# A change to a kernel

A Trainium2 kernel in raw Bass. Each change is traced through the code before it is run; then its result is given, and at the end why.

## The inputs

From the reference program:

~~~python
kernel_name = 'mk_gnn_ffn_d2_gnn_r16_70a71f'
~~~

The reference program's inputs, by name, type and shape:

~~~text
x: float32 [6250, 256]
src: int32 [100000]
dst: int32 [100000]
edge_attr_64: float32 [100000, 64]
L0_gnn_u: float32 [64, 128]
L0_gnn_W1: float32 [448, 512]
L0_gnn_b1: float32 [512]
L0_gnn_W2: float32 [512, 256]
L0_gnn_b2: float32 [256]
L0_ffn_Wr: float32 [256, 8]
L0_ffn_br: float32 [8]
L0_ffn_W1: float32 [8, 256, 512]
L0_ffn_b1: float32 [8, 512]
L0_ffn_W2: float32 [8, 512, 256]
L0_ffn_b2: float32 [8, 256]
L0_ffn_gamma: float32 [256]
L0_ffn_beta: float32 [256]
L1_gnn_W: float32 [256, 256]
L1_ffn_gate_w: float32 [256, 8]
L1_ffn_gate_b: float32 [8]
L1_ffn_w1: float32 [8, 256, 1024]
L1_ffn_b1: float32 [8, 1024]
L1_ffn_w2: float32 [8, 1024, 256]
L1_ffn_b2: float32 [8, 256]
~~~

## The kernel

This version passes the check below. Parts that the changes do not touch are left out, as marked.

~~~python
import concourse.bass as bass
from concourse import mybir
from contextlib import ExitStack
NODES, EDGES, D, DE, DG = 6250, 100000, 256, 64, 128
P = 125
T, ET = NODES // P, EDGES // P
GT = 2
G, N = T // GT, GT * P
EB = 10
B = ET // EB
K = 5
HID0, HID1, HID2 = 512, 512, 1024
E, CAP = 8, 977
SLOTS = 1000
ST = SLOTS // P
HB = B // 2
CB = (4, 12, 8, 8, 8, 20, 12, 8)
CFIRST = tuple(sum(CB[:c]) for c in range(len(CB)))
CLAST = tuple(CFIRST[c] + CB[c] - 1 for c in range(len(CB)))
GA = 14
BR = 128
# ... lines 22 to 28 left out
ND = 5
DB = CFIRST[ND]
CAPS = (2, 3, 2, 2, 2)
RANGES = ((288, (0, 1), 0), (352, (2,), 0), (464, (3,), 0), (304, (4,), 0), (304, (4,), 304))
# ... lines 33 to 39 left out
KS = TB * sum(STEP_TILES[:-1])
# ... lines 41 to 47 left out
NB = NODES + 128
IW = 128 + E
FIRST_OF_RANGE = tuple(min(r for r in range(len(RANGES)) if c in RANGES[r][1]) for c in range(ND))
MADD = tuple((r, c) for r in range(len(RANGES)) for c in RANGES[r][1])
WP = GA // 2
# ... lines 53 to 59 stand in the diff
ZHALF = 7
ROW_PARTS = (slice(0, 120), slice(120, P))
PW = 16 * len(ROW_PARTS)
CT = ET // G
ZSEM = (0, 1, 2, 2, 3, 3, 4, 4)
HW = EB // 2
MEAN, RSTD, PROB = range(D, D + 3)
XW = D + 3
EPS = 1e-5
# ... lines 69 to 73 left out
    def __init__(self, sem=None):
        self.sem, self.base, self.k = sem, 0, 0
    def up(self):
        self.k += 1
        return 1
# ... lines 79 to 81 left out
    per = 0
# ... lines 83 to 85 left out
        per = steps.value() - had
# ... lines 87 to 103 left out
def build(nc, a, out):
    f32, f32r, bf16, i32, u32 = mybir.dt.float32, mybir.dt.float32r, mybir.dt.bfloat16, mybir.dt.int32, mybir.dt.uint32
    ALU, ACT, AX = mybir.AluOpType, mybir.ActivationFunctionType, mybir.AxisListType.X
    ctx = ExitStack()
    with ctx:
        def sb(name, shape, dt=f32):
            return ctx.enter_context(nc.sbuf_tensor(name, shape, dt))
# ... lines 111 to 116 left out
        def dram(name, rows, cols):
            return nc.dram_tensor(name, (rows, cols), f32, kind="Internal").ap()
# ... lines 119 to 124 left out
        tab_kept = dram("tab_kept", BR, 2 * ND * TB + ND)
        sorted_ends = nc.dram_tensor("sorted_ends", (BR, 2, KS), f32, kind="Internal").ap()
        x3_rows = dram("x3_rows", NODES, XW)
        x_area = area("x", [128, T * D])
        x = x_area[0:P, :].rearrange("p (t d) -> p t d", t=T)
        big = area("big", [128, T * D])
        mid = area("mid", [128, 10240])
        hT = area("hT", [128, 2, 8, N])
        xg_area = area("xg", [P, 2 * GT * D])
        xg = xg_area[:, :].rearrange("p (s t d) -> p s t d", s=2, t=GT)
# ... lines 135 to 150 stand in the diff
        ones = ones_all[0:P, :]
        iota_f = sb("lo_iota", [128, 2 * P])
        lo_iota = iota_f[0:P, :]
# ... lines 154 to 175 left out
        mv1 = sb("mv1", [P, T, 2])
        rstd1 = sb("rstd1", [P, T])
# ... lines 178 to 180 left out
        dis = sb("dis", [P, T])
# ... lines 182 to 201 left out
        ps = ctx.enter_context(nc.psum_tensor("ps", [128, 8, 512], f32))
        lo_near, hi_near, one_near = ps[:, 7, 256:256 + BR], ps[0:P, 7, 256 + BR:256 + BR + T], ps[0:P, 7, 256 + BR + T:257 + BR + T]
        def cut(area, rows, at, size):
            return area[0:rows, at:at + size], at + size
        rowb, o = cut(big, P, 0, 2 * EB * P)
        S, o = cut(big, P, o, 2 * EB * P)
# ... lines 208 to 210 left out
        S = S.rearrange("p (s t q) -> p s t q", s=2, t=EB)
# ... lines 212 to 239 left out
        node_hot, _ = cut(big, BR, o, 2 * GA * BR)
        rows2 = rows2.rearrange("p (s t d) -> p s t d", s=NS, t=GA)
        node_hot = node_hot.rearrange("p (s t q) -> p s t q", s=2, t=GA)
        ohl, o = cut(big, P, o, CT * P)
        ohh, o = cut(big, P, o, CT * T)
# ... lines 245 to 250 stand in the diff
        raw_i = mid[0:100, 7200:9200].bitcast(i32).rearrange("t (k c p) -> t k c p", k=2, c=8)
        raw_f = mid[0:100, 5200:7200].rearrange("t (k c p) -> t k c p", k=2, c=8)
        hits = [mid[0:P, (2 + k) * ET:(3 + k) * ET] for k in range(2)]
        agg = mid[0:BR, 0:TB * DE].rearrange("p (t d) -> p t d", t=TB)
        keep, o = cut(mid, BR, 3200, 2 * GA * NK)
# ... lines 256 to 264 left out
        def over(name, area, at, shape):
            return nc.alloc_sbuf_tensor_at(name, shape, f32r, offset=place[area] + 4 * at)
# ... lines 267 to 272 left out
        wB2_hi = over("wB2_hi", "mid", 6144, [128, 8, D])
        xB_hi = over("xB_hi", "mid", 8192, [128, 2, 2, N])
        xB_lo = over("xB_lo", "mid", 9192 + 24, [128, 2, 2, N])
        h0_whole = ends[:, 0:2 * 8 * N].rearrange("p (s m n) -> p s m n", s=2, m=8)
        h0_lo = over("h0_lo", "ends", 0, [128, 2, 8, N])
# ... lines 278 to 285 stand in the diff
        accT = big[:, 0:2 * NB].rearrange("p (c n) -> p c n", c=2)
        mg4 = mid[0:P, 0:4 * HW * D].rearrange("p (s t d) -> p s t d", s=4, t=HW)
        onto = mid[0:P, 5120:5120 + 4 * HW * WN].rearrange("p (s t q) -> p s t q", s=4, t=HW)
        adj = over("adj", "mid", 7040, [128, 2, 512])
        node_sel, o = cut(mid, BR, 8064, 2 * 5 * BR // 2)
# ... lines 291 to 294 left out
        for _, c in MADD:
# ... lines 296 to 302 left out
        kept_dst, o = cut(hT_flat, BR, o, KS)
# ... lines 304 to 308 left out
        kept_lo = xTg[:, :, :, :].rearrange("p a c n -> p (a c n)")[:, 0:KS]
        idx4 = idx_a[:, :, :].rearrange("p s (j k) -> p (s j) k", j=2)
        tab_in = ends[:, 2800:2800 + 2 * ND * TB + ND]
# ... lines 312 to 324 stand in the diff
        g50 = xg[:, :, :, :].rearrange("p s t d -> p (s t d)")[:, 0:16 * T].rearrange("p (k t) -> p k t", k=16)
        prob = row3[:, :, PROB - D]
        acc_gate = wk_area[0:P, 0:2 * T * E].rearrange("p (t c e) -> p t c e", t=T, c=2)
        x_gate = yb[:, :, :, :].rearrange("p s t d -> p (s t d)")[:, 0:T * E]
# ... lines 329 to 334 left out
        mean_part, o = cut(ends, P, o, T * E)
        in_row, o = cut(ends, P, o, T * E)
        tiles_before, o = cut(ends, P, o, T * E)
        expert_hot, o = cut(ends, P, o, T * E // 2)
        assert o <= KEPT
# ... lines 340 to 357 stand in the diff
        xT_lo = over("xT_lo", "x", 4000, [128, 2, 2, N])
        h_whole = x_area[:, 5000:5000 + 8 * N].rearrange("p (m n) -> p m n", m=8)
        w1_hi = [over("w1_hi0", "x", 7000, [128, 2, HID2]), over("w1_hi1", "big", XE, [128, 2, HID2])]
        w2_hi = [over("w2_hi0", "x", 7000 + 2 * HID2, [128, 8, D]), over("w2_hi1", "big", XE + 2 * HID2, [128, 8, D])]
        w1_lo = over("w1_lo", "mid", 0, [128, 2, 2, HID2])
# ... lines 363 to 372 left out
        h_v = h_rows.rearrange("(t p) d -> p t d", p=P)
        hp_v = h_parts[0:NODES, :].rearrange("(t p) d -> p t d", p=P)
        ns_v = [t[0:NODES, :].rearrange("(t p) d -> p t d", p=P) for t in node_sum]
        x3_v = x3_rows.rearrange("(t p) d -> p t d", p=P)
        s_dve, s_pool = sem("dve_steps"), sem("pool_steps")
        s_raw, s_x, s_wA, s_cst, s_wB, s_b2r = sem("raw_ends_in"), sem("x_in"), sem("wA_in"), sem("small_in"), sem("wB_in"), sem("b2rows_in")
# ... lines 379 to 393 left out
        s_v0, s_r0, s_x0 = sem("ln0_var"), sem("ln0_rstd"), sem("ln0_rows")
# ... lines 395 to 399 left out
        s_kept, s_back, s_xhi, s_xlo, s_hBhi, s_hBlo = sem("ends_kept"), sem("ends_back"), sem("xn_hi"), sem("xn_lo"), sem("ffn0_hidden_hi"), sem("ffn0_hidden_lo")
        s_hB, s_hBe, s_oB, s_oBe = sem("ffn0_hidden_in_psum"), sem("ffn0_hidden_in_sbuf"), sem("ffn0_out_in_psum"), sem("ffn0_out_read")
        s_vB, s_rB = sem("lnB_var"), sem("lnB_rstd")
        s_v2, s_r2, s_x2, s_t2, s_t2e = sem("ln2_var"), sem("ln2_rstd"), sem("ln2_rows"), sem("ln2_T_in_psum"), sem("ln2_T_in_sbuf")
        s_hm, s_hrow, s_hw = sem("h_in_psum"), sem("h_in_sbuf"), [sem(f"h_written{i}") for i in range(2)]
# ... lines 405 to 414 left out
        s_hot, s_from = sem("slot_onehots_set"), sem("slot_indices_set")
        s_xe, s_wE = [sem(f"slot_rows_in{i}") for i in range(2)], [sem(f"wE_in{i}") for i in range(2)]
# ... lines 417 to 428 left out
        s_hplo, HPLO = s_h1, 2 * G
        s_endk, ENDK = s_raw, 32
        s_tabs, TABS = s_t1, G
# ... lines 432 to 437 stand in the diff
        s_tp, TP = [s_bA, s_bAset], 1
        QN = E * ST // GT
        QE = ST // GT
# ... lines 441 to 450 left out
        def _(sp):
# ... lines 452 to 499 left out
            sp.dma_start(tab_kept, btab).then_inc(s_kept, 16)
            sp.wait_ge(s_kset, ND * TB)
            sp.dma_start(sorted_ends, kept).then_inc(s_endk, 16)
# ... lines 503 to 506 left out
            for k in range(2):
# ... lines 508 to 512 left out
                with nc.allow_non_contiguous_dma(reason="a bias as a column"):
                    sp.dma_start(bB1[:, 4 * k:4 * k + 4],
# ... lines 515 to 538 stand in the diff
            def load_parts():
                for r in range(len(RANGES)):
# ... lines 541 to 554 left out
                for k in range(K):
                    sp.dma_start(tab[:, s, k], ns_v[k][:, bass.ds(g * GT, GT), :]).then_inc(s_drow[s], 16)
# ... lines 557 to 562 stand in the diff
                    sp.wait_ge(s_mt[k], 16 * EB // K * B)
                in_turns(sp, steps, load_tables, G, 2, 3, 2)
# ... lines 565 to 584 left out
            with nc.allow_non_contiguous_dma(reason="three columns of the experts' rows"):
                for p in ROW_PARTS:
                    sp.dma_start(x3_v[p, :, D:XW], row3[p]).then_inc(s_prob, 16)
            for i in range(2):
                sp.wait_ge(s_rows[i], PW * ((G + 1 - i) // 2))
            for k in range(OUT_COPIES):
                n = slice(k * NODES // OUT_COPIES, (k + 1) * NODES // OUT_COPIES)
                sp.dma_start(out[n, :], x3_rows[n, 0:D]).then_inc(s_base, 16)
# ... lines 593 to 599 left out
                sp.wait_ge(s_sc[s], 16 * GT * QN // 2)
            sp.wait_ge(s_base, 16 * OUT_COPIES)
# ... lines 602 to 607 stand in the diff
                act.dma_start(sorted_z[0][:, j * GA * RW:(j + 1) * GA * RW], z[:, 0:GA * RW]).then_inc(s_zreg[ZSEM[0]], 16)
            def low_column(b):
                c, k, n = chunk_of(b), b % NV, slice(b * EB, (b + 1) * EB)
                if b == CFIRST[c]:
# ... lines 612 to 617 left out
                act.activation(to_row[k], pos[:, n], ACT.Copy).then_inc(s_col, 1)
# ... lines 619 to 624 left out
            with nc.allow_non_contiguous_dma(reason="biases and u[0] as columns"):
                act.dma_start(b1A[:, :], a["L0_gnn_b1"].rearrange("(c p) -> p c", p=128)).then_inc(s_cst, 16)
                act.dma_start(u0[:, :], a["L0_gnn_u"][0:1, :].rearrange("a p -> p a")).then_inc(s_cst, 16)
            act.dma_start(b2A[:, :], row("L0_gnn_b2")).then_inc(s_cst, 16)
            act.dma_start(wr[:, :, :], a["L0_ffn_Wr"].rearrange("(c p) e -> p c e", p=128)).then_inc(s_cst, 16)
            act.dma_start(rt[:, 0, :], a["L0_ffn_br"].rearrange("(a e) -> a e", a=1)).then_inc(s_cst, 16)
            act.dma_start(gamma[:, :], row("L0_ffn_gamma")).then_inc(s_cst, 16)
            act.dma_start(beta[:, :], row("L0_ffn_beta")).then_inc(s_cst, 16)
            act.dma_start(wG[:, :, :], a["L1_gnn_W"].rearrange("(c p) e -> p c e", p=128)).then_inc(s_cst, 16)
            act.dma_start(gw[:, :, :], a["L1_ffn_gate_w"].rearrange("(c p) e -> p c e", p=128)).then_inc(s_cst, 16)
            act.dma_start(gb[:, :], row("L1_ffn_gate_b")).then_inc(s_cst, 16)
            for b in range(NV, XH_AT):
                low_column(b)
# ... lines 638 to 643 stand in the diff
                i_ = act.activation(biasA[:, m:m + 1], ps[:, 5, m:m + 1], ACT.Identity, bias=b1A[:, m:m + 1])
            i_.then_inc(s_bAset, 1)
            act.wait_ge(s_bAset, 1)
            blocks = iter(range(XH_AT, B))
            def T0_copy(g, s):
                act.wait_ge(s_t0, g + 1)
                act.activation(xTg[:, s], ps[:, s, 0:2 * N].rearrange("p (c n) -> p c n", c=2), ACT.Copy).then_inc(s_t0e, 1)
# ... lines 651 to 733 left out
            def x_hi(g, s):
                if not (isinstance(g, int) and g < 2):
                    act.wait_ge(s_hB, g * 4 - 4)
                act.activation(xB_hi[:, s], xnT[:, :, bass.ds(g * N, N)], ACT.Copy).then_inc(s_xhi, 1)
            def T2_copy(g, s):
# ... lines 739 to 751 stand in the diff
                    act.wait_ge(s_hBe, g * 4 + (i + 1))
                    act.activation(h_hi[:, s, 2 * i:2 * i + 2, :], h0_whole[:, s, 2 * i:2 * i + 2, :], ACT.Copy).then_inc(s_hBhi, 1)
                if not (isinstance(g, int) and g < 2):
                    act.wait_ge(s_oB, g - 1)
                for i in range(4):
                    act.wait_ge(s_hB, g * 4 + (i + 1))
# ... lines 758 to 830 left out
            def copy_turn(r, i):
                for m in range(4):
# ... lines 833 to 840 left out
                    hb = r * 16 + i * 4 + m + 2
# ... lines 842 to 853 left out
            def msg_copy(b, s=None):
# ... lines 855 to 859 left out
                act.activation(ms[:, s].rearrange("p (h t) d -> p h (t d)", h=5), ps[0:P, 0:5, :], ACT.Copy).then_inc(s_mcp, 1)
            def acc_gate_copy(g, s=None):
                s = g % 2 if s is None else s
                act.wait_ge(s_accT, ACCT + g + 1)
                act.activation(acc_gate[:, bass.ds(g * GT, GT)], ps[0:P, 2 * s:2 * s + 2, 0:2 * IW].rearrange("p t (c n) -> p t c n", c=2)[:, :, :, 128:IW], ACT.Copy).then_inc(s_l3, 1)
            def gate_copy(g, s=None):
                s = g % 2 if s is None else s
# ... lines 867 to 873 stand in the diff
                act.wait_ge(s_accT, ACCT + 1)
                act.activation(gate_sum, ps[0:P, 5, 0:E], ACT.Copy)
                in_turns(act, Steps(), acc_gate_copy, G, 2, 1, 2)
            with act.Else():
# ... lines 878 to 885 left out
                act.activation(gate_sum, ps[0:P, 5, 0:E], ACT.Copy).then_inc(s_t3e, 1)
# ... lines 887 to 915 left out
            def expert(e, es=None):
                last = isinstance(e, int) and e == E - 1
# ... lines 918 to 938 left out
        def _(pool):
# ... lines 940 to 962 left out
            nc.gpsimd.tensor_scalar(spare[:, :], iota_i[0:P, 0:1], float(NODES), None, ALU.add).then_inc(s_const, 1)
            def put_rows(b, k, c):
# ... lines 965 to 967 left out
                for i in range(EB):
                    nc.gpsimd.indirect_dma_start(sorted_rows[c], bass.IndirectOffsetOnAxis(to_row[k][:, i:i + 1], 0), va[k][:, i, :], None).then_inc(s_put[k], 16)
            def put_blocks(c, first, last):
                with pool.Fori(first // NV, last // NV) as i:
                    for k in range(NV):
                        put_rows(i * NV + k, k, c)
# ... lines 974 to 988 stand in the diff
            nc.gpsimd.tensor_tensor(dis[:, :], deg[:, :], neg_half[:, :], ALU.pow).then_inc(s_pool, steps.up())
            pool.wait_ge(s_pool, steps.value())
            nc.gpsimd.tensor_tensor(dis[:, :], dis[:, :], has[:, :], ALU.mult).then_inc(s_dis, 1)
            def mlp_roots(g, s=None):
                s = g % 2 if s is None else s
                root(s_v1, s_r1, g + 1, rstd1[:, bass.ds(g * GT, GT)], var2[:, s, :])
            in_turns(pool, steps, mlp_roots, G, 0, 3, 2)
            def hidden0_lo(g, s, quarters):
                for i in quarters:
                    m = slice(2 * i, 2 * i + 2)
# ... lines 999 to 1006 stand in the diff
                if not (fixed and g == 0):
                    root(s_vB, s_rB, g, rstd[:, 1 - s, :], var[:, 1 - s, :])
# ... lines 1009 to 1012 left out
                if not (fixed and g == 0):
                    root(s_v2, s_r2, g, rstd2[:, 1 - s, :], var2[:, 1 - s, :])
            hidden0_lo(0, 0, range(4))
            in_turns(pool, steps, ffn0, G, 4, 3, 2)
            root(s_vB, s_rB, G, rstd[:, (G - 1) % 2, :], var[:, (G - 1) % 2, :])
            h_lo_part(G - 3)
# ... lines 1019 to 1029 stand in the diff
                for i in range(HW):
                    nc.gpsimd.indirect_dma_start(mg4[:, s, i, :], None, h_rows, bass.IndirectOffsetOnAxis(idx4[:, s, i:i + 1], 0)).then_inc(s_gk[s], 16)
            def gather(b, s):
# ... lines 1033 to 1036 left out
                for i in range(EB):
                    nc.gpsimd.indirect_dma_start(mg[:, s, i, :], None, h_rows, bass.IndirectOffsetOnAxis(idx_a[:, s, i:i + 1], 0)).then_inc(s_gk[2 * s + i // HW], 16)
# ... lines 1039 to 1050 left out
            def gate_logits(first, last):
# ... lines 1052 to 1057 left out
                def settle():
                    pool.wait_ge(s_pool, steps.value())
# ... lines 1060 to 1068 left out
                nc.gpsimd.tensor_tensor(y, y, a_token(dis[:, n]), ALU.mult).then_inc(s_pool, steps.up())
                nc.gpsimd.tensor_tensor(m, x_gate.rearrange("p (t e) -> p t e", t=T)[:, n, :], m, ALU.subtract).then_inc(s_pool, steps.up())
# ... lines 1071 to 1076 left out
            with pool.If_eq(pool.to_reg(pool.value_load(in_order[0:1, 0:1], min_val=0, max_val=1)), 1):
                in_turns(pool, steps, gather_in_order, NHB, 4, 4, 4)
                for first, last in GATE_BATCHES:
                    gate_logits(first, last)
# ... lines 1081 to 1086 stand in the diff
            for c in range(T // EB):
                pool.wait_ge(s_col64, COL64 + c + 1)
                if c >= 2:
                    pool.wait_ge(s_grk, c)
                nc.gpsimd.tensor_tensor(token_parts[:, c % 2, :, 0, :], hi_hot[:, c % 2],
                                        hi_iota[:, c * EB:(c + 1) * EB].unsqueeze(2).to_broadcast([P, EB, E * ST]), ALU.mult).then_inc(s_tp[1], 1)
            def hidden_lo(q, s):
                if not (isinstance(q, int) and q < 2):
                    pool.wait_ge(s_o5, q - 1)
                for i in range(4):
                    m = slice(2 * i, 2 * i + 2)
                    pool.wait_ge(s_hhi, q * 4 + (i + 1))
                    nc.gpsimd.tensor_tensor(h_lo[:, s, m, :], h_whole[:, m, :], h_hi[:, s, m, :].bitcast(f32), ALU.subtract).then_inc(s_hlo, 1)
            def scatter_results(q, es, j):
# ... lines 1101 to 1111 stand in the diff
                for j in range(QE):
                    q, s = e * QE + j, j % 2
# ... lines 1114 to 1123 left out
            for i in range(2):
                pool.wait_ge(s_rows[i], PW * ((G + 1 - i) // 2))
# ... lines 1126 to 1138 left out
        def _(dve):
# ... lines 1140 to 1142 left out
            def settle(c=st):
                dve.wait_ge(c.sem, c.value())
# ... lines 1145 to 1250 left out
            def x_stats(b, s=None, c=st):
# ... lines 1252 to 1260 left out
                v.tensor_copy(mv1[:, bass.ds(tiles, 5), :], mv5[:, :, :]).then_inc(c.sem or s_dve, c.up())
# ... lines 1262 to 1268 stand in the diff
            v.tensor_copy(raw_f, raw_i).then_inc(s_start, 1)
# ... lines 1270 to 1274 left out
            for c in range(ND):
                b_ = EB * CFIRST[FIRST_OF[c]]
                v.tensor_scalar(windows[:, 2 * CFIRST[c]:2 * (CLAST[c] + 1)], dst_f[0:1, b_:b_ + 1].to_broadcast([1, 2 * CB[c]]),
                                float(NB - SPAN[c]), None, ALU.min).then_inc(s_dve, st.up())
            v.tensor_copy(windows[:, HB0:2 * B], dst_f[0:1, HB0 * HW:ET].rearrange("a (b k) -> a b k", k=HW)[:, :, 0:1].rearrange("a b k -> a (b k)")).then_inc(s_sch, 1)
            v.tensor_scalar(bk_ge[0:1, 0:ND * TB], btab[0:1, 0:ND * TB], float(min(CAPS)), None, ALU.is_gt).then_inc(s_dve, st.up())
            settle()
            v.tensor_scalar(bk_ge[0:1, TB:2 * TB], btab[0:1, TB:2 * TB], float(CAPS[1]), None, ALU.is_gt).then_inc(s_dve, st.up())
# ... lines 1283 to 1297 left out
            def count_hot(q, s):
# ... lines 1299 to 1301 left out
                v.tensor_tensor(ohh[:, s], hi_near.unsqueeze(1).to_broadcast([P, CT, T]),
                                hi[:, n].unsqueeze(2).to_broadcast([P, CT, T]), ALU.is_equal).then_inc(s_dve, st.up())
                v.tensor_tensor(ohl[:, s], lo_near[0:P, 0:P].unsqueeze(1).to_broadcast([P, CT, P]),
                                lo[:, n].unsqueeze(2).to_broadcast([P, CT, P]), ALU.is_equal).then_inc(s_csel, 1)
            def ln0_rows(g, s=None):
# ... lines 1307 to 1310 left out
                for t in range(GT):
                    n = bass.ds(g * GT + t, 1)
                    i_ = v.tensor_scalar(xg[:, s, t, :], x[:, n, :].rearrange("p a d -> p (a d)"),
# ... lines 1314 to 1319 stand in the diff
            dve.wait_ge(s_cmm, G)
# ... lines 1321 to 1324 left out
            def sorted_hot(g, s=None, kept=True):
# ... lines 1326 to 1331 left out
                v.tensor_tensor(node_hot[:, s % 2], lo_near.unsqueeze(1).to_broadcast([BR, GA, BR]),
                                rows2[:, s, :, CW:CW + 1].to_broadcast([BR, GA, BR]), ALU.is_equal).then_inc(s_hot2, 1)
# ... lines 1334 to 1472 left out
            def ffn0(g, s=None):
# ... lines 1474 to 1504 left out
                for t in range(GT):
# ... lines 1506 to 1512 stand in the diff
                rows = accT[:, :, bass.ds(word, WN)]
                dve.wait_ge(s_pair, hb + 1)
                if not (isinstance(hb, int) and hb == 0):
                    dve.wait_ge(s_acc, hb)
# ... lines 1517 to 1537 left out
            def select_turn(r, i):
                for m in range(4):
                    for k in range(3 * m, 3 * m + 3):
                        select_edges(r, i * 12 + k + 1, r * TB + k + 1, i)
                    hb = r * 16 + i * 4 + m - 1
# ... lines 1543 to 1617 left out
            def sum_tables(g, s, turn):
                c = unsorted
                dve.wait_ge(s_drow[s], turn * (16 * K) + 16 * (B // 2))
                for k in range(1, K):
                    o_ = acc[:, bass.ds(g * GT, GT), :] if k == K - 1 else yb[:, s]
                    v.tensor_tensor(o_, tab[:, s, 0] if k == 1 else yb[:, s], tab[:, s, k], ALU.add).then_inc(
# ... lines 1624 to 1626 left out
            def gate_constants(c):
                v.memset(in_row, 1.0).then_inc(c.sem, c.up())
                v.memset(tiles_before, 0.0).then_inc(c.sem, c.up())
# ... lines 1630 to 1636 stand in the diff
                settle(c)
                v.memset(in_row.rearrange("p (e t) -> p e t", e=E)[:, :, 0:1], 0.0).then_inc(c.sem, c.up())
            def gate_logits(first, c):
# ... lines 1640 to 1644 left out
                v.tensor_scalar(rstd1[:, n], mv1[:, n, 1:2].rearrange("p t a -> p (t a)"), EPS, None, ALU.add).then_inc(s_v3, 1)
                v.tensor_copy(row3[:, n, 0:1], mv1[:, n, 0:1]).then_inc(c.sem, c.up())
                v.tensor_tensor(y, acc_gate[:, n, 0, :], acc_gate[:, n, 1, :], ALU.add).then_inc(c.sem, c.up())
                settle(c)
                v.tensor_tensor(m, row3[:, n, 0:1].to_broadcast([P, k, E]), gate_sum.unsqueeze(1).to_broadcast([P, k, E]), ALU.mult).then_inc(c.sem, c.up())
                step(y, y, dis[:, n].unsqueeze(2).to_broadcast([P, k, E]), ALU.mult)
                step(m, x_gate.rearrange("p (t e) -> p t e", t=T)[:, n, :], m, ALU.subtract)
                step(l, m, y, ALU.add)
                dve.wait_ge(s_r3, 1)
# ... lines 1654 to 1663 stand in the diff
                for g in range(G):
                    add_sums(g, g % 2)
# ... lines 1666 to 1728 left out
            v.scalar_tensor_tensor(g50[:, 10, :], g50[:, 7, :], -float(P), g50[:, 5, :], ALU.mult, ALU.add).then_inc(s_dve, st.up())
            tt(g50[:, 9, :], g50[:, 9, :], g50[:, 7, :], ALU.add)
            v.scalar_tensor_tensor(g50[:, 11, :], g50[:, 5, :], float(CAP), g50[:, 9, :], ALU.is_lt, ALU.mult).then_inc(s_gate, 1)
            dve.wait_ge(s_gate, 4)
            settle()
            for c in range(T // EB):
                s, n = c % 2, slice(c * EB, (c + 1) * EB)
                if c >= 2:
# ... lines 1737 to 1748 stand in the diff
            ts(slot_none, slot_token, 0.0, float(NODES + 1), ALU.is_equal, ALU.mult)
            v.scalar_tensor_tensor(slot_to, slot_token, -1.0, slot_none, ALU.add, ALU.add).then_inc(s_dve, st.up())
            def split_weights(e, es, k):
                piece = weight_piece(k, w1E[:, es], w2E[:, es])
                dve.wait_ge(s_whi, e * 4 + (k + 1))
                v.tensor_tensor(weight_piece(k, w1_lo[:, es], w2_lo[:, es]), piece, weight_piece(k, w1_hi[es], w2_hi[es]).bitcast(f32),
                                ALU.subtract).then_inc(s_wlo, 1)
            def T5_lo(q, s):
                dve.wait_ge(s_t5hi, q + 1)
                v.tensor_tensor(xT_lo[:, s], ps[:, s, 0:2 * N].rearrange("p (c n) -> p c n", c=2), xT_hi[:, s].bitcast(f32), ALU.subtract).then_inc(s_t5lo, 1)
# ... lines 1759 to 1765 left out
            def expert_out(e, es=None):
                fixed = isinstance(e, int)
                es = e % 2 if es is None else es
                for j in range(QE):
# ... lines 1770 to 1772 left out
                    last = fixed and e == E - 1
# ... lines 1774 to 1783 left out
                    if not (last and j >= QE - 3):
                        _, es3, j3 = of_expert(e, es, j + 3)
# ... lines 1786 to 1820 left out
        def _(pe):
# ... lines 1822 to 1892 left out
            def bucket_sums(g, s=None):
                s = g % NS if s is None else s
                _, pairs = nc.values_load_multi_w_load_instructions(place_words[0:1, bass.ds(g * WP, WP)], engines=[pe.engine], min_val=0, max_val=4096 * 4096 - 1)
# ... lines 1896 to 2034 left out
            def adjacency(r, q, i):
                w, chunks, _ = RANGES[r]
# ... lines 2037 to 2136 left out
            for c in range(T // EB):
                pe.wait_ge(s_hot, c + 1)
# ... lines 2139 to 2145 stand in the diff
                pe.wait_ge(s_xn, q + 1)
                if not (isinstance(q, int) and q < 2):
# ... lines 2148 to 2177 left out
            def expert(e, es=None):
                last = isinstance(e, int) and e == E - 1
# ... lines 2180 to 2212 left out
    return run(nc, [arrays], core_ids=[0]).results[0]["out_0"]
~~~

## The check

Each version is built for the chip and then run in the instruction-level simulator with its race detector on. The run must end, and the outputs must be finite and agree with the reference within bounds. A version can fail by a data race, a semaphore race, a deadlock, NaN or inf, wrong values, a read of memory that it has not written, or a refusal by the build. The simulator fills memory that was never written with NaN and refuses most reads of bytes that still belong to an earlier tile. The race detector takes semaphore waits and drains, with what follows from them, as order. Queue order serves between TensorE's matmuls and transposes, except in the row-tile case below; on another engine it does not order a compute instruction's write after an earlier compute instruction's read, whatever the distance. It also counts as data races, when nothing orders them, two engines on one PSUM bank and 32-partition quadrant, reads included; two matmuls from different row tiles of one tiling mode into one bank and quadrant; and two Pool instructions in which different Q7 cores both read or both write the same 16 partitions, the cores being counted from each operand's start partition. A wait on an engine's compute instruction covers its earlier compute instructions. Most reads of SBUF or PSUM bytes last written under another tensor's name are refused, padding included.

## Change 1, to the kernel above

~~~diff
--- before.py
+++ after.py
@@ -53,7 +53,6 @@
 NV = 4
 NS = 4
 FAR = 65536.0
-ROOT_AT = 20
 XH_AT = 30
 A2_AT = 42
 WEIGHTS_AT = 28
@@ -135,16 +134,17 @@
         inv = sb("inv", [BR, TB])
         xh = sb("xh", [P, 2, GT, D])
         xTg = area("xTg", [128, 2, 2, N])
-        yb = sb("yb", [P, 2, GT, D])
-        wk_area = sb("wk", [P, 2 * GT * D])
-        wk = wk_area[:, :].rearrange("p (s t d) -> p s t d", s=2, t=GT)
+        yb_all = sb("yb", [128, 2, GT, D])
+        yb = yb_all[0:P, :, :, :]
+        wk_area = sb("wk", [128, 2 * GT * D])
+        wk = wk_area[0:P, :].rearrange("p (s t d) -> p s t d", s=2, t=GT)
         ends = area("ends", [128, 2 * 8 * N])
         KEPT = 3 * ET
         src_f, dst_f = ends[0:P, 0:ET], ends[0:P, ET:2 * ET]
         not_dst = ends[0:P, 2 * ET:KEPT]
         aT = ends[0:DE, KEPT:KEPT + 2 * N].rearrange("p (s n) -> p s n", s=2)
-        idx_a = sb("idx_a", [P, 2, EB], u32)
-        idx_b = sb("idx_b", [P, 2, EB], u32)
+        idx_all = [sb("idx_a", [128, 2, EB], u32), sb("idx_b", [128, 2, EB], u32)]
+        idx_a, idx_b = (i[0:P, :, :] for i in idx_all)
         ident = sb("ident", [128, 128])
         before = sb("before", [P, P])
         ones_all = sb("ones", [128, P])
@@ -245,6 +245,7 @@
         ohl = ohl.bitcast(bf16).rearrange("p (s t q) -> p s t q", s=2, t=CT)
         ohh = ohh.bitcast(bf16).rearrange("p (s t q) -> p s t q", s=2, t=CT)
         assert max(o, EB * max(CB) * TB) <= 11000
+        root_of, root_step = xg_area[:, 0:T], xg_area[:, T:2 * T]
         hi, lo = mid[0:P, 0:ET], mid[0:P, ET:2 * ET]
         hl_i = mid[0:P, 2 * ET:3 * ET].bitcast(i32)
         hl_w = mid[0:P, 3 * ET:4 * ET]
@@ -278,8 +279,10 @@
         h_hi = over("h_hi", "hT", 0, [128, 2, 8, N])
         wrow = wk[0:1, 0].rearrange("a t d -> a (t d)")[:, 0:2 * P].rearrange("a (k p) -> a k p", k=2)
         b2rows = wk[0:1, 1]
-        h_row = wk_area[:, GT * D:2 * GT * D].rearrange("p (t d) -> p t d", t=GT)
+        h_row = wk_area[0:P, GT * D:2 * GT * D].rearrange("p (t d) -> p t d", t=GT)
         h_part_r = over("h_part_r", "xg", 0, [P, GT, 2, D])
+        h_part_last = over("h_part_last", "mid", 2 * HW * D, [P, GT, 2, D])
+        h_row_last = mid[0:P, 0:GT * D].rearrange("p (t d) -> p t d", t=GT)
         mg = mid[0:P, 0:2 * EB * D].rearrange("p (s t d) -> p s t d", s=2, t=EB)
         ms = mid[0:P, 2 * EB * D:4 * EB * D].rearrange("p (s t d) -> p s t d", s=2, t=EB)
         acc = big[0:P, 0:T * D].rearrange("p (t d) -> p t d", t=T)
@@ -312,13 +315,13 @@
         near = ps[:, 6, 0:500]
         tab = mid[0:P, 0:2 * K * GT * D].rearrange("p (s k t d) -> p s k t d", s=2, k=K, t=GT)
         row3 = xg_area[:, 16 * T:(16 + XW - D) * T].rearrange("p (t c) -> p t c", t=T)
-        lo_hot, o = cut(big, P, 0, EB * P)
+        lo_hot, o = cut(big, P, 0, EB * 128)
         hi_hot, o = cut(big, P, o, EB * E * ST)
         token_parts, o = cut(big, P, o, 2 * EB * E * ST)
         lo_hot = lo_hot.bitcast(bf16).rearrange("p (s t q) -> p s t q", s=2, t=EB)
         hi_hot = hi_hot.bitcast(bf16).rearrange("p (s t q) -> p s t q", s=2, t=EB)
         token_parts = token_parts.bitcast(bf16).rearrange("p (s t k q) -> p s t k q", s=2, t=EB, k=2)
-        slot_token, slot_none, slot_from, slot_to = (wk_area[0:P, k * E * ST:(k + 1) * E * ST] for k in range(4))
+        slot_token, slot_none, slot_from, slot_to = (wk_area[:, k * E * ST:(k + 1) * E * ST] for k in range(4))
         slot_from, slot_to = slot_from.bitcast(u32), slot_to.bitcast(u32)
         gate = big[0:P, 8240:8240 + 10 * T * E].rearrange("p (k q) -> p k q", k=10)
         gate3 = gate.rearrange("p k (t e) -> p k t e", t=T)
@@ -340,18 +343,19 @@
         before_b, o = cut(ends, P, 3300, (P + 1) // 2)
         ones_b, o = cut(ends, P, o, (P + 1) // 2)
         hi_keys, o = cut(ends, P, o, E * ST // 2)
-        lo_keys, o = cut(ends, P, o, (P + 1) // 2)
+        lo_keys, o = cut(ends, P, o, 128 // 2)
         left, o = cut(ends, P, o, E)
         one_up, o = cut(ends, P, o, 1)
         expert_hot = expert_hot.bitcast(bf16)
         before_b, ones_b = before_b.bitcast(bf16)[:, 0:P], ones_b.bitcast(bf16)[:, 0:P]
-        hi_keys, lo_keys = hi_keys.bitcast(bf16), lo_keys.bitcast(bf16)[:, 0:P]
+        hi_keys, lo_keys = hi_keys.bitcast(bf16), lo_keys.bitcast(bf16)
         logit3, sum3, mean3, hot3 = (r.rearrange("p (t e) -> p t e", t=T) for r in (logit, sum_part, mean_part, expert_hot))
-        from_idx = idx_a[:, :, 0:ST]
-        out_idx = idx_b[:, :, 0:ST]
+        from_idx = idx_all[0][:, :, 0:ST]
+        out_idx = idx_all[1][:, :, 0:ST]
         XE = -(-2 * ST * XW // 8) * 8
         assert XE + 2 * HID2 + 8 * D <= 8240
-        xe = big[0:P, 0:2 * ST * XW].rearrange("p (s t d) -> p s t d", s=2, t=ST)
+        xe_all = big[:, 0:2 * ST * XW].rearrange("p (s t d) -> p s t d", s=2, t=ST)
+        xe = xe_all[0:P, :, :, :]
         w1E = mid[:, 0:2 * 2 * HID2].rearrange("p (s c f) -> p s c f", s=2, c=2)
         w2E = mid[:, 4096:4096 + 2 * 8 * D].rearrange("p (s c d) -> p s c d", s=2, c=8)
         h_lo = over("h_lo", "x", 0, [128, 2, 8, N])
@@ -432,6 +436,8 @@
         s_lnb, LNB = s_v0, 1
         s_z, Z1 = s_csel, G
         s_yr, YR = s_hist, 3 * len(CB)
+        s_spare, SPARE = s_back, 16
+        s_hlast, HLAST = [s_cst, s_wA], [160, 64]
         s_m3, M3 = s_pos, len(CB)
         s_gl, GL = s_words, len(CB)
         s_col64, COL64 = s_deg, 1
@@ -515,24 +521,30 @@
                                  a["L0_ffn_b1"][bass.ds(e, 1)].rearrange("a (c p) -> p (a c)", p=128)).then_inc(s_wB, 16)
                 sp.dma_start(b2rows[:, k, :], a["L0_ffn_b2"][bass.ds(e, 1)]).then_inc(s_b2r, 16)
             def store_h(g, s=None):
+                last = isinstance(g, int) and g == G - 1
+                row_, part_ = (h_row_last, h_part_last) if last else (h_row, h_part_r)
                 if isinstance(g, int) and g == G - 2:
                     sp.wait_ge(s_oB, G)
                     sp.dma_start(ends[0:P, 0:KEPT], ends_kept).then_inc(s_back, 16)
+                    sp.dma_start(tab_in, tab_kept).then_inc(s_back, 16)
+                    sp.dma_start(kept_dst, sorted_ends[:, 1, :]).then_inc(s_back, 16)
+                if last:
+                    sp.wait_ge(s_hm, G)
+                    sp.dma_start(kept_lo, sorted_ends[:, 0, :]).then_inc(s_back, 16)
                 sp.wait_ge(s_hplo, HPLO + g + 1)
                 for p in ROW_PARTS:
-                    sp.dma_start(h_v[p, bass.ds(g * GT, GT), :], h_row[p]).then_inc(s_hw[0], 16)
-                    sp.dma_start(hp_v[p, bass.ds(g * GT, GT), :], h_part_r[p, :, :, :].bitcast(f32).rearrange("p t k d -> p t (k d)")).then_inc(s_hw[1], 16)
+                    sp.dma_start(h_v[p, bass.ds(g * GT, GT), :], row_[p]).then_inc(s_hlast[0] if last else s_hw[0], 16)
+                for p in ROW_PARTS:
+                    sp.dma_start(hp_v[p, bass.ds(g * GT, GT), :], part_[p, :, :, :].bitcast(f32).rearrange("p t k d -> p t (k d)")).then_inc(s_hlast[1] if last else s_hw[1], 16)
             in_turns(sp, steps, store_h, G, 2, 3, 2)
-            sp.dma_start(tab_in, tab_kept).then_inc(s_back, 16)
-            sp.dma_start(kept_dst, sorted_ends[:, 1, :]).then_inc(s_back, 16)
-            sp.dma_start(kept_lo, sorted_ends[:, 0, :]).then_inc(s_back, 16)
-            for k in range(2):
-                sp.wait_ge(s_hw[k], PW * G)
+            sp.wait_ge(s_hw[1], PW * (G - 1))
             def load_h(r, h, q, i, slot):
                 if not (isinstance(i, int) and q + 12 * i < 3):
                     sp.wait_ge(s_prod, PROD + q + 12 * i - 2)
                 sp.dma_start(h_in_r[:, slot].bitcast(f32).rearrange("p k d -> p (k d)"), h_parts.rearrange("(b p) d -> b p d", p=BR)[bass.ds(h, 1)].rearrange("a p d -> p (a d)")).then_inc(s_hin[slot], 16)
             def h_turn(r, i):
+                if isinstance(i, int) and (r, i) == (0, 3):
+                    sp.wait_ge(s_hlast[1], HLAST[1] + PW)
                 for k in range(12):
                     q = r * TB + k + 1
                     load_h(r, i * 12 + k + 1, q, i, q % 3)
@@ -557,6 +569,7 @@
             with sp.If_eq(sp.to_reg(sp.value_load(in_order[0:1, 0:1], min_val=0, max_val=1)), 1):
                 load_parts()
             with sp.Else():
+                sp.wait_ge(s_hlast[1], HLAST[1] + PW)
                 sp.wait_ge(s_branch, 1)
                 in_turns(sp, steps, load_dst, B, 2, 2, 2)
                 for k in range(K):
@@ -602,6 +615,7 @@
         @block.scalar
         def _(act):
             steps = Steps()
+            act.dma_start(yb_all[P:128, :, :, :].rearrange("p s t d -> p (s t d)"), a["edge_attr_64"][0:48, :].rearrange("(p r) d -> p (r d)", p=128 - P)).then_inc(s_spare, 16)
             act.wait_ge(s_start, 1)
             act.wait_ge(s_va[0], 16)
             for j in range(CG[0]):
@@ -638,6 +652,8 @@
                 j = b - NV
                 if j < T // EB:
                     act.dma_start(x[:, j * EB:(j + 1) * EB, :], x_in[:, j * EB:(j + 1) * EB, :]).then_inc(s_x, 16)
+            act.wait_ge(s_v0, 1)
+            act.activation(rstd1[:, :], root_of, ACT.Sqrt).then_inc(s_r0, 1)
             act.wait_ge(s_bA, 1)
             act.wait_ge(s_cst, 160)
             for m in range(4):
@@ -739,13 +755,15 @@
                 act.wait_ge(s_t2, g + 1)
                 act.activation(xTg[:, s], ps[:, 0, 0:2 * N].rearrange("p (c n) -> p c n", c=2), ACT.Copy).then_inc(s_t2e, 1)
             def h_copy(g, s):
+                last = isinstance(g, int) and g == G - 1
+                row_, part_ = (h_row_last, h_part_last) if last else (h_row, h_part_r)
                 act.wait_ge(s_hm, g + 1)
-                if not (isinstance(g, int) and g == 0):
+                if not (last or isinstance(g, int) and g == 0):
                     for k in range(2):
                         act.wait_ge(s_hw[k], g * PW)
                 for t in range(GT):
-                    act.activation(h_row[:, t], ps[0:P, 7, t * D:(t + 1) * D], ACT.Copy, scale=dis[:, bass.ds(g * GT + t, 1)])
-                    i_ = act.activation(h_part_r[:, t, 0], ps[0:P, 7, t * D:(t + 1) * D], ACT.Copy, scale=dis[:, bass.ds(g * GT + t, 1)])
+                    act.activation(row_[:, t], ps[0:P, 7, t * D:(t + 1) * D], ACT.Copy, scale=dis[:, bass.ds(g * GT + t, 1)])
+                    i_ = act.activation(part_[:, t, 0], ps[0:P, 7, t * D:(t + 1) * D], ACT.Copy, scale=dis[:, bass.ds(g * GT + t, 1)])
                 i_.then_inc(s_hrow, 1)
             def hidden0(g, s):
                 def hi(i):
@@ -867,7 +885,7 @@
                 act.wait_ge(s_t3, g + 1)
                 act.activation(xTg[:, s], ps[:, 2 + s, 0:2 * N].rearrange("p (c n) -> p c n", c=2), ACT.Copy).then_inc(s_t3e, 1)
             act.wait_ge(s_sched, 1)
-            act.wait_ge(s_back, 64)
+            act.wait_ge(s_back, SPARE + 64)
             with act.If_eq(act.to_reg(act.value_load(in_order[0:1, 0:1], min_val=0, max_val=1)), 1):
                 act.activation(x_now, x[:, 0, :], ACT.Copy).then_inc(s_t3e, 1)
                 in_order_copies()
@@ -974,15 +992,12 @@
             def root(ready, done, n, out_, in_):
                 pool.wait_ge(ready, n)
                 nc.gpsimd.tensor_tensor(out_, in_, neg_half[:, 0:in_.shape[1]], ALU.pow).then_inc(done, 1)
+            pool.wait_ge(s_spare, 16)
             for c in range(len(CB)):
                 pool.wait_ge(s_zreg[ZSEM[c]], 16 * sum(CG[k] for k in range(len(CB)) if ZSEM[k] == ZSEM[c]))
                 if CB[c] == NV:
                     for k in range(NV):
                         put_rows(CFIRST[c] + k, k, c)
-                elif CFIRST[c] < ROOT_AT <= CLAST[c]:
-                    put_blocks(c, CFIRST[c], ROOT_AT)
-                    root(s_v0, s_r0, 1, rstd1[:, :], rstd1[:, :])
-                    put_blocks(c, ROOT_AT, CLAST[c] + 1)
                 else:
                     put_blocks(c, CFIRST[c], CLAST[c] + 1)
             pool.wait_ge(s_deg, 1)
@@ -999,8 +1014,9 @@
                     pool.wait_ge(s_hBhi, g * 4 + (i + 1))
                     nc.gpsimd.tensor_tensor(h0_lo[:, s, m, :], h0_whole[:, s, m, :], h_hi[:, s, m, :].bitcast(f32), ALU.subtract).then_inc(s_hBlo, 1)
             def h_lo_part(g):
+                row_, part_ = (h_row_last, h_part_last) if isinstance(g, int) and g == G - 1 else (h_row, h_part_r)
                 pool.wait_ge(s_hrow, g + 1)
-                nc.gpsimd.tensor_tensor(h_part_r[:, :, 1], h_row, h_part_r[:, :, 0].bitcast(f32), ALU.subtract).then_inc(s_hplo, 1)
+                nc.gpsimd.tensor_tensor(part_[:, :, 1], row_, part_[:, :, 0].bitcast(f32), ALU.subtract).then_inc(s_hplo, 1)
             def ffn0(g, s=None):
                 fixed = isinstance(g, int)
                 s = g % 2 if s is None else s
@@ -1019,11 +1035,13 @@
             root(s_v2, s_r2, G, rstd2[:, (G - 1) % 2, :], var2[:, (G - 1) % 2, :])
             h_lo_part(G - 2)
             h_lo_part(G - 1)
-            for k in range(2):
-                pool.wait_ge(s_hw[k], PW * G)
+            pool.wait_ge(s_hw[0], PW * (G - 1))
+            pool.wait_ge(s_hlast[0], HLAST[0] + PW)
             def gather_in_order(hb, s=None):
                 s = hb % 4 if s is None else s
                 pool.wait_ge(s_idx, hb + 1)
+                if isinstance(hb, int) and hb == 2:
+                    pool.wait_ge(s_hlast[1], HLAST[1] + PW)
                 if not (isinstance(hb, int) and hb < 4):
                     pool.wait_ge(s_pair, hb - 3)
                 pool.nop(nofuse=True)
@@ -1081,6 +1099,7 @@
                 root(s_v3, s_r3, 1, row3[:, GATE_LAST:T, 1:2].rearrange("p t a -> p (t a)"), rstd1[:, GATE_LAST:T])
             with pool.Else():
                 pool.wait_ge(s_fzd, 16 * 8 * K)
+                pool.wait_ge(s_hlast[1], HLAST[1] + PW)
                 gather(0, 0)
                 in_turns(pool, steps, messages, B, 2, 2, 2)
                 root(s_v3, s_r3, 1, row3[:, :, 1:2].rearrange("p t a -> p (t a)"), rstd1[:, :])
@@ -1101,11 +1120,11 @@
                 pool.wait_ge(s_y5, q + 1)
                 pool.nop(nofuse=True)
                 for t in range(GT):
-                    nc.gpsimd.indirect_dma_start(out, bass.IndirectOffsetOnAxis(out_idx[:, es, GT * j + t:GT * j + t + 1], 0), yb[:, j % 2, t, :],
+                    nc.gpsimd.indirect_dma_start(out, bass.IndirectOffsetOnAxis(out_idx[:, es, GT * j + t:GT * j + t + 1], 0), yb_all[:, j % 2, t, :],
                                                  None, bounds_check=NODES - 1, oob_is_err=False).then_inc(s_sc[j % 2], 16)
             def gather_rows(es, j):
                 for t in range(GT * j, GT * (j + 1)):
-                    nc.gpsimd.indirect_dma_start(xe[:, es, t, :], None, x3_rows, bass.IndirectOffsetOnAxis(from_idx[:, es, t:t + 1], 0)).then_inc(s_xe[j % 2], 16)
+                    nc.gpsimd.indirect_dma_start(xe_all[:, es, t, :], None, x3_rows, bass.IndirectOffsetOnAxis(from_idx[:, es, t:t + 1], 0)).then_inc(s_xe[j % 2], 16)
             def expert(e, es=None):
                 fixed = isinstance(e, int)
                 es = e % 2 if es is None else es
@@ -1262,7 +1281,7 @@
                 settle(c)
             dve.wait_ge(s_x, 16 * (T // EB))
             in_turns(dve, st, x_stats, T // 5, 2, 0, 2)
-            v.tensor_scalar(rstd1[:, :], mv1[:, :, 1:2].rearrange("p t a -> p (t a)"), EPS, None, ALU.add).then_inc(s_v0, 1)
+            v.tensor_scalar(root_of, mv1[:, :, 1:2].rearrange("p t a -> p (t a)"), EPS, None, ALU.add).then_inc(s_v0, 1)
             for c in range(4, len(CB)):
                 positions(c)
             dve.wait_ge(s_raw, 32)
@@ -1314,6 +1333,17 @@
                                          mv1[:, n, 0:1].rearrange("p a d -> p (a d)"), rstd1[:, n], ALU.subtract, ALU.mult)
                 i_.then_inc(s_x0, 1)
             dve.wait_ge(s_r0, 1)
+            v.reciprocal(rstd1[:, :], rstd1[:, :]).then_inc(s_dve, st.up())
+            settle()
+            for _ in range(2):
+                v.tensor_tensor(root_step, rstd1[:, :], rstd1[:, :], ALU.mult).then_inc(s_dve, st.up())
+                settle()
+                v.tensor_tensor(root_step, root_step, root_of, ALU.mult).then_inc(s_dve, st.up())
+                settle()
+                v.tensor_scalar(root_step, root_step, -0.5, 1.5, ALU.mult, ALU.add).then_inc(s_dve, st.up())
+                settle()
+                v.tensor_tensor(rstd1[:, :], rstd1[:, :], root_step, ALU.mult).then_inc(s_dve, st.up())
+                settle()
             in_turns(dve, st, ln0_rows, G, 2, 1, 2)
             dve.wait_ge(s_schp, 2)
             v.tensor_scalar(in_order[:, :], ps[0:1, 4, 16:17], bk_ge[0:1, 250:251], float(EDGES), ALU.subtract, ALU.is_equal).then_inc(s_sched, 1)
@@ -1506,7 +1536,15 @@
                     i_ = v.tensor_scalar(xh[:, s, t, :], x[:, bass.ds(g * GT + t, 1), :].rearrange("p a d -> p (a d)"),
                                          mv2[:, s, t, 0:1], rstd2[:, s, t:t + 1], ALU.subtract, ALU.mult)
                 i_.then_inc(s_x2, 1)
+                if fixed and g >= G - 3:
+                    n = 2 * NB // 3
+                    if g == G - 3:
+                        dve.wait_ge(s_hB, 4 * G - 4)
+                        dve.wait_ge(s_xlo, G)
+                        dve.wait_ge(s_xhi, G)
+                    v.memset(big[:, (g - G + 3) * n:(g - G + 4) * n], 0.0).then_inc(s_dve, st.up())
             in_turns(dve, st, ffn0, G, 2, 3, 2)
+            settle()
             def add_window(hb, s):
                 word = dve.value_load(at_words[0:1, bass.ds(hb, 1)], min_val=0, max_val=NODES)
                 word = nc.s_assert_within(word, 0, NODES, skip_runtime_bounds_check_because="a window starts at a node")
@@ -1630,7 +1668,7 @@
                 v.tensor_copy(before_b, before[:, :]).then_inc(c.sem, c.up())
                 v.tensor_copy(ones_b, ones).then_inc(c.sem, c.up())
                 v.tensor_copy(hi_keys, lo_iota[:, 1:1 + E * ST]).then_inc(c.sem, c.up())
-                v.tensor_scalar(lo_keys, lo_iota[:, 0:P], -float(P), None, ALU.add).then_inc(c.sem, c.up())
+                v.tensor_scalar(lo_keys, lo_iota[:, 0:128], -float(P), None, ALU.add).then_inc(c.sem, c.up())
                 v.tensor_scalar(left, e_iota[:, :], -1.0, float(E), ALU.mult, ALU.add).then_inc(c.sem, c.up())
                 v.tensor_scalar(one_up, n_iota[:, 0:1], 1.0, None, ALU.add).then_inc(c.sem, c.up())
                 v.tensor_scalar(tile_end, e_iota[:, :], float(P), None, ALU.mult).then_inc(c.sem, c.up())
@@ -1654,10 +1692,7 @@
                 step(l, l, row3[:, n, 1:2].to_broadcast([P, k, E]), ALU.mult)
                 step(l, l, gb[:, :].unsqueeze(1).to_broadcast([P, k, E]), ALU.add)
             dve.wait_ge(s_dis, 1)
-            dve.wait_ge(s_xlo, G)
-            v.memset(big[:, 0:2 * NB], 0.0).then_inc(s_dve, st.up())
-            settle()
-            dve.wait_ge(s_back, 64)
+            dve.wait_ge(s_back, SPARE + 64)
             with dve.If_eq(dve.to_reg(dve.value_load(in_order[0:1, 0:1], min_val=0, max_val=1)), 1):
                 in_order_sums()
                 gate_constants(sorted_)
@@ -1737,12 +1772,12 @@
                     dve.wait_ge(s_grk, c)
                 v.tensor_tensor(hi_hot[:, s], hi_keys.unsqueeze(1).to_broadcast([P, EB, E * ST]),
                                 g50[:, 11, n].unsqueeze(2).to_broadcast([P, EB, E * ST]), ALU.is_equal).then_inc(s_col64, 1)
-                v.tensor_tensor(lo_hot[:, s], lo_keys.unsqueeze(1).to_broadcast([P, EB, P]),
-                                g50[:, 10, n].unsqueeze(2).to_broadcast([P, EB, P]), ALU.is_equal).then_inc(s_hot, 1)
+                v.tensor_tensor(lo_hot[:, s], lo_keys.unsqueeze(1).to_broadcast([P, EB, 128]),
+                                g50[:, 10, n].unsqueeze(2).to_broadcast([P, EB, 128]), ALU.is_equal).then_inc(s_hot, 1)
             dve.wait_ge(s_grk, T // EB + 1)
-            v.tensor_copy(slot_none, ps[0:P, 4, E * ST:2 * E * ST]).then_inc(s_dve, st.up())
-            settle()
-            v.scalar_tensor_tensor(slot_token, ps[0:P, 4, 0:E * ST], float(P), slot_none, ALU.mult, ALU.add).then_inc(s_dve, st.up())
+            v.tensor_copy(slot_none, ps[:, 4, E * ST:2 * E * ST]).then_inc(s_dve, st.up())
+            settle()
+            v.scalar_tensor_tensor(slot_token, ps[:, 4, 0:E * ST], float(P), slot_none, ALU.mult, ALU.add).then_inc(s_dve, st.up())
             settle()
             ts(slot_from, slot_token, -1.0, 0.0, ALU.add, ALU.max)
             v.tensor_copy(from_idx[:, 0, :], slot_from[:, 0:ST]).then_inc(s_from, 1)
@@ -2139,7 +2174,7 @@
                 for k in range(2):
                     pe.wait_ge(s_tp[k], TP + c + 1)
                 for i in range(EB):
-                    i_ = mm(ps[0:P, 4, 0:2 * E * ST], lo_hot[:, c % 2, i, :], token_parts[:, c % 2, i, :, :].rearrange("p k q -> p (k q)"),
+                    i_ = mm(ps[:, 4, 0:2 * E * ST], lo_hot[:, c % 2, i, :], token_parts[:, c % 2, i, :, :].rearrange("p k q -> p (k q)"),
                             start=(c == 0 and i == 0), stop=(c == T // EB - 1 and i == EB - 1))
                 i_.then_inc(s_grk, 1)
             def T5(q, s):
~~~

### Trace

**1. The hunks in diff order.**
- Constants: `ROOT_AT` goes.
- Storage: `yb`, `wk`, `idx_a`, `idx_b` get 128 partitions; `yb`, `wk`, `idx_a`, `idx_b` remain 0:P views.
- `root_of`, `root_step`: xg words 0..49 and 50..99.
- `h_part_last` (mid words 2560..3583) and `h_row_last` (mid 0..511).
- `lo_hot`, `lo_keys`, the slot rows, `from_idx`, `out_idx`, `xe_all`: 125 to 128 wide.
- Semaphores: `s_spare` on `s_back`; `s_hlast` on `s_cst` and `s_wA`.
- SP: three reloads move into `store_h`; the last group uses `s_hlast`; new waits in `h_turn` and the Else arm.
- ACT: spare-row DMA, Sqrt, last `h_copy`, `SPARE + 64`.
- Pool: root removed, `s_spare` wait, new waits, 128-row indirect DMAs.
- DVE: reciprocal and Newton steps, `memset` of `big` in three parts inside `ffn0`, wider one-hots.
- PE: `ps[:, 4, 0:128]` output over 128 partitions.

**2. Spare rows of `yb`.** `yb_all[P:128]` is 3 partitions of 2·2·256 = 1024 words. `edge_attr_64[0:48]` with p=3 gives 16 rows of 64 = 1024. The shapes agree, and a DMA may start at partition 125. All other printed `yb` accesses use 0:P. Pool reads rows 125..127 in the scatter, after `pool.wait_ge(s_spare, 16)`.

**3. Counts on `s_back`.** Spare 16, then `ends_kept`, `tab_in`, `kept_dst`, `kept_lo`: 80 in all. ACT and DVE wait for 80. Could the early wait for 16 be met by a reload? The reloads follow `s_oB >= G`, which needs Pool's `hidden0_lo`, itself after Pool's wait. No.

**4. Slot rows 125..127.** `lo_keys` is iota − 125, so −125..2, exact in bf16; 64 words hold 128 elements. `g50[:, 10]` is position − 125·hi, with a one-based hi (`hi_keys` starts at iota 1), so −125..−1 for a kept token. Keys 0, 1 and 2 match no kept token; a dropped token has hi zeroed by the `is_lt`/`mult` line, so `hi_hot` is zero. Output rows 125..127 are therefore 0. `slot_none` becomes 6251, `slot_to` = −1 + 6251 = 6250, beyond `bounds_check=NODES - 1` = 6249, so the spare rows are dropped. `slot_from` = max(−1, 0) = 0, a valid row of `x3_rows`. The index tiles are filled over 128 rows by copies from 128-row slot tiles, as in `from_idx[:, 0, :]`. Bank 4 rows 125..127 are written by the same matmul, M = 128, N = 128.

**5. Sizes in `big` and `ends`.** `lo_hot` 1280, `hi_hot` 640, `token_parts` 1280: ends at 3200, below `XE` 4144 and below the gate area at 8240. Ends keys: 3300 + 63 + 63 + 32 + 64 + 8 + 1 = 3531, below 4000. `xe_all` adds rows 125..127 of the same columns.

**6. Root by ACT.** DVE writes `root_of`, `s_v0` becomes 1; ACT waits and writes `rstd1`, `s_r0` 1; DVE waits. Can ACT's wait close a cycle? ACT waits after `low_column(29)`. Block 29 is in chunk 3 (24..31), and DVE computes `positions` 4 and up only after `s_v0`. DVE also needs `s_x` 80; ACT issues those five loads at b = 4..8, before this wait. No cycle. Pool's chunk 2 (16..23) is now one loop 4..6, without any root.

The DVE chain: y = 1/sqrt(v), then y·(1.5 − 0.5·v·y²), twice. Each step is followed by `settle()`, including the last before `ln0_rows`, so no stale read, and overwriting xg in `ln0_rows` follows completed reads. Whether something in the omitted lines writes xg between `s_v0` and `s_r0` is not visible.

**7. Last group's buffers.** `h_copy(24)` waits `s_hm >= 25`. Matmuls complete in program order by the Trainium skill's TensorE page, so the FFN weights in mid are no longer read. The last copy skips the `s_hw` waits because it writes other bytes. Pool computes part 1 from the same named tensors; SP waits `s_hplo`.

Totals: `s_hw[k]` = 24·32 = 768, matching `PW * (G - 1)`. `s_cst` has ten printed loads, 160, then 192. The base 64 on `s_wA` rests on lines left out.

**8. Reuse of mid by the gathers.** `mg4` slots are 1280 words: slot 0 is 0..1279, slot 2 is 2560..3839. `h_row_last` lies in slot 0; Pool waits `s_hlast[0]` at 192 before any gather. `h_part_last` lies in slot 2; `hb == 2` waits `s_hlast[1]`. The call `in_turns(pool, steps, gather_in_order, NHB, 4, 4, 4)` appears to keep 0..3 as Python ints, as the existing `hb < 4` test needs. The Else arm waits before `gather(0, 0)`. `h_rows` is complete in DRAM by then through both row waits.

**9. `h_parts` read by SP.** Groups 0..23 cover rows below 6000. Block 46 (5888..6015) is the first touching the last group. Turns 0..2 load blocks up to 36; turn 3 loads 37..48, and waits first at `(r, i) == (0, 3)`. Does i arrive as an int? The call is in omitted lines. If i were a register there, the wait would vanish; this remains the unverified point. Later ranges come after.

**10. xg after the stores.** Pool no longer waits `s_hw[1]` for groups up to 23. SP does, before `load_h` and before either arm, and the later `row3` writes follow sums fed by those loads. `h_row` in wk is overwritten by `acc_gate` only after sums depending on Pool's gathers, which follow `s_hw[0]`.

**11. Earlier reloads.** `tab_in` and `kept_dst` are issued after `s_oB >= 25`: the FFN reads of ends and hT are over, `h_hi` filling all 4000 words of hT. `kept_lo` overwrites xTg after `s_hm >= 25`, when PE has finished the h products. The old place guaranteed no further PE progress than that.

**12. Memset of `big`.** 2·6378 = 12756, thirds of 4252: 0, 4252, 8504, ending at 12756. In `ffn0(22)` DVE waits `s_hB >= 96`, `s_xlo >= 25`, `s_xhi >= 25`. Can these be unmet for ever? The ln2 rows of group 22 need `s_r2 >= 23`, which Pool posts in its `ffn0(23)`. The prologue does `hidden0_lo(0)`, so the loop apparently splits g + 1, that is group 24, around that root. That already needs xB for group 24. If the split came later in the call, ACT, PE and Pool would still have to advance without DVE; `x_hi(24)` needs only `s_hB >= 92`. A cycle is not shown. xnT reads are covered by `s_xhi` and `s_xlo`. The three increments go through `st.up()` in fixed trips and `settle()` follows the loop before `add_window`.

**13. Weighing.** No printed line yields a fault. The riskiest new access is SP's read of the last `h_parts` blocks, closed by `sp.wait_ge(s_hlast[1], HLAST[1] + PW)` provided turn 3 is unrolled. Next is the early memset, closed by the `s_xhi`/`s_xlo` waits. If a fault exists it would most likely be a data race in omitted code. The forecast is a pass.

Verdict before the run: it passes the check (chance of passing: 73 in 100).

### Result

The version passed the check. It also gave the right result on a Trainium2 chip.

## Why change 1 passed

A near version failed with a data race:

~~~text
RaceCondition: Single-core race (core 0)
WRITE(mid) without proper synchronization with prior op READ(h_part_last_58) that updates wA_in to 80, but this WRITE only waited on wA_in >= 64. Both are SDMA packets (numbered per (queue, engine) ring, over the whole run, in the order their producers registered them): prior is packets on HWDGE queue of SP (qSPDynamicHW) engines 0,1,2,3,4,5,6,7,8,9,10,11,12,13,14 (#311 on engine 0); current is packets on SWDGE queue 0 (qPoolDynamic) engines 0,1,2,3,4 (#800 on engine 0): different DMA queues, and nothing but a waited semaphore orders packets across queues. Remedy: wait the earlier DMA's semaph [cut]
[cut]
~~~

From that version to this one:

~~~diff
--- before.py
+++ after.py
@@ -282,6 +282,6 @@
         h_row = wk_area[0:P, GT * D:2 * GT * D].rearrange("p (t d) -> p t d", t=GT)
         h_part_r = over("h_part_r", "xg", 0, [P, GT, 2, D])
-        h_part_last = over("h_part_last", "mid", 0, [P, GT, 2, D])
-        h_row_last = mid[0:P, GT * 2 * D:GT * 3 * D].rearrange("p (t d) -> p t d", t=GT)
+        h_part_last = over("h_part_last", "mid", 2 * HW * D, [P, GT, 2, D])
+        h_row_last = mid[0:P, 0:GT * D].rearrange("p (t d) -> p t d", t=GT)
         mg = mid[0:P, 0:2 * EB * D].rearrange("p (s t d) -> p s t d", s=2, t=EB)
         ms = mid[0:P, 2 * EB * D:4 * EB * D].rearrange("p (s t d) -> p s t d", s=2, t=EB)
@@ -1041,4 +1041,6 @@
                 s = hb % 4 if s is None else s
                 pool.wait_ge(s_idx, hb + 1)
+                if isinstance(hb, int) and hb == 2:
+                    pool.wait_ge(s_hlast[1], HLAST[1] + PW)
                 if not (isinstance(hb, int) and hb < 4):
                     pool.wait_ge(s_pair, hb - 3)
@@ -1098,4 +1100,5 @@
             with pool.Else():
                 pool.wait_ge(s_fzd, 16 * 8 * K)
+                pool.wait_ge(s_hlast[1], HLAST[1] + PW)
                 gather(0, 0)
                 in_turns(pool, steps, messages, B, 2, 2, 2)
~~~

The tightest spot is the reuse of `mid` by Pool's gathers while SP is still storing the last group's parts. In the near version `h_part_last` began at word 0, covering 0..1023. The first slot of `mg4` is 0..1279, and Pool had waited only for `s_hlast[0]`, the count of the `h_row_last` stores.

The message shows the gap. The store reading `h_part_last` raises `wA_in` to 80, one 16 above `HLAST[1]` = 64, while the write to `mid` on Pool's SWDGE queue had waited only for 64. The writer is likely the first gather; the message gives its queue, engines and packet number, not the instruction.

The passing version swaps the places. `h_row_last` lies at 0..511, behind `pool.wait_ge(s_hlast[0], HLAST[0] + PW)`. `h_part_last` lies at 2560..3583, inside slot 2 (2560..3839), and `hb == 2` first waits for `s_hlast[1]` at 64 + 32 = 96. The Else arm has the same wait before `gather(0, 0)`.

The deciding rule is in the message and in the Trainium skill's DMA page: nothing orders DMAs across queues but a wait for the full completion count. The near version on a chip: not run.

The trace in hindsight. The forecast was right. Step 8 decided it: it placed both new buffers in the gather slots and matched each to its wait. 

Step 7 left the base of 64 on `s_wA` to omitted lines; the message's 64 and 80 agree with it. Step 8's integer `hb` and step 9's integer `i` were guesses about omitted unrolling. The simulator pass supports the integer `hb` only if the in-order arm is the one that ran, which the result does not say; there a missing `hb == 2` wait would leave a race like the near one. Step 12 guessed how Pool's `ffn0` is split; the finished run shows there is no deadlock there. The arm not taken is not shown by the result. Step 13 ranked SP's `h_parts` read first, while the near failure lay in step 8's place.

To carry over. When a store's source is moved into a buffer that gathers on another DMA queue refill, compute each slot's word range and check that the first gather into an overlapping slot is ordered, by a wait or what follows from one, after that particular store completes; the full count of a sibling issued before it does not show that.
